# A change to a kernel

A Trainium2 kernel in raw Bass. Each change is traced through the code before it is run; then its result is given, and at the end why.

## The reference

~~~python
import numpy as np
import jax
import jax.numpy as jnp
def _softmax(x, axis=-1):
    return jax.nn.softmax(x, axis=axis)
def _gelu(x):
    return jax.nn.gelu(x, approximate=True)
def _silu(x):
    return jax.nn.silu(x)
def _sigmoid(x):
    return jax.nn.sigmoid(x)
def _layernorm(x, axis=-1, eps=1e-05):
    m = jnp.mean(x, axis=axis, keepdims=True)
    v = jnp.var(x, axis=axis, keepdims=True)
    return (x - m) / jnp.sqrt(v + eps)
def _scatter_add(tgt, idx, src, axis=0):
    return tgt.at[idx].add(src)
def _segment_sum(src, seg, n):
    return jax.ops.segment_sum(src, seg, n)
kernel_name = 'mk_adaln_d1_jaxref_r2_3463e7'
def setup_inputs(seed: int=0):
    np.random.seed(seed)
    _w = jnp.asarray
    def _L0_attn_setup():
        import jax, jax.numpy as jnp
        import numpy as np
        D_MODEL = 512
        N_HEAD = 16
        SEG = 128
        HEAD_DIM = D_MODEL // N_HEAD
        SCALE = 1.0 / HEAD_DIM ** 0.5
        key = jax.random.key(seed)
        ks = jax.random.split(key, 9)
        B, L, D = (4, 2048, D_MODEL)
        s = 1.0 / np.sqrt(D)
        x = jax.random.normal(ks[0], (B, L, D), dtype=jnp.float32)
        Wq = jax.random.uniform(ks[1], (D, D), jnp.float32, -s, s)
        bq = jax.random.uniform(ks[2], (D,), jnp.float32, -s, s)
        Wk = jax.random.uniform(ks[3], (D, D), jnp.float32, -s, s)
        bk = jax.random.uniform(ks[4], (D,), jnp.float32, -s, s)
        Wv = jax.random.uniform(ks[5], (D, D), jnp.float32, -s, s)
        bv = jax.random.uniform(ks[6], (D,), jnp.float32, -s, s)
        Wo = jax.random.uniform(ks[7], (D, D), jnp.float32, -s, s)
        bo = jax.random.uniform(ks[8], (D,), jnp.float32, -s, s)
        return {'x': x, 'Wq': Wq, 'bq': bq, 'Wk': Wk, 'bk': bk, 'Wv': Wv, 'bv': bv, 'Wo': Wo, 'bo': bo}
    _L0_attn_in = _L0_attn_setup()
    def _L0_ffn_setup():
        import jax, jax.numpy as jnp
        import numpy as np
        B, S, D, H, E = (8, 1024, 512, 2048, 16)
        key = jax.random.key(seed)
        ks = jax.random.split(key, 4)
        sd = 1.0 / np.sqrt(D).astype(np.float32)
        sh = 1.0 / np.sqrt(H).astype(np.float32)
        return {'x': jax.random.normal(ks[0], (B, S, D), jnp.float32), 'Wg': jax.random.normal(ks[1], (D, E), jnp.float32) * sd, 'bg': jnp.zeros((E,), jnp.float32), 'W1': jax.random.normal(ks[2], (E, D, H), jnp.float32) * sd, 'b1': jnp.zeros((E, H), jnp.float32), 'W2': jax.random.normal(ks[3], (E, H, D), jnp.float32) * sh, 'b2': jnp.zeros((E, D), jnp.float32)}
    _L0_ffn_in = _L0_ffn_setup()
    _L0_c = _w((lambda *s: np.random.randn(*s).astype(np.float32) * 0.05)(4, 512))
    _L0_wmod = _w((lambda *s: np.random.randn(*s).astype(np.float32) * 0.05)(512, 6 * 512) * 512 ** (-0.5))
    _d = {'L0_attn_x': _L0_attn_in['x'], 'L0_attn_Wq': _L0_attn_in['Wq'], 'L0_attn_bq': _L0_attn_in['bq'], 'L0_attn_Wk': _L0_attn_in['Wk'], 'L0_attn_bk': _L0_attn_in['bk'], 'L0_attn_Wv': _L0_attn_in['Wv'], 'L0_attn_bv': _L0_attn_in['bv'], 'L0_attn_Wo': _L0_attn_in['Wo'], 'L0_attn_bo': _L0_attn_in['bo'], 'L0_ffn_Wg': _L0_ffn_in['Wg'], 'L0_ffn_bg': _L0_ffn_in['bg'], 'L0_ffn_W1': _L0_ffn_in['W1'], 'L0_ffn_b1': _L0_ffn_in['b1'], 'L0_ffn_W2': _L0_ffn_in['W2'], 'L0_ffn_b2': _L0_ffn_in['b2'], 'L0_c': _L0_c, 'L0_wmod': _L0_wmod}
    _x0 = _d['L0_attn_x']
    _d['L0_attn_x'] = jax.random.normal(jax.random.fold_in(jax.random.key(seed), 1), (4, 2048, 512), dtype=_x0.dtype)
    del _x0
    return _d
def reference(L0_attn_x, L0_attn_Wq, L0_attn_bq, L0_attn_Wk, L0_attn_bk, L0_attn_Wv, L0_attn_bv, L0_attn_Wo, L0_attn_bo, L0_ffn_Wg, L0_ffn_bg, L0_ffn_W1, L0_ffn_b1, L0_ffn_W2, L0_ffn_b2, L0_c, L0_wmod):
    def _L0_attn_ref(x, Wq, bq, Wk, bk, Wv, bv, Wo, bo):
        import jax, jax.numpy as jnp
        import numpy as np
        D_MODEL = 512
        N_HEAD = 16
        SEG = 128
        HEAD_DIM = D_MODEL // N_HEAD
        SCALE = 1.0 / HEAD_DIM ** 0.5
        B, L, D = x.shape
        n_seg = L // SEG
        xs = x.reshape(B, n_seg, SEG, D)
        Q = jnp.einsum('bnsd,ed->bnse', xs, Wq) + bq
        K = jnp.einsum('bnsd,ed->bnse', xs, Wk) + bk
        V = jnp.einsum('bnsd,ed->bnse', xs, Wv) + bv
        scores = jnp.einsum('bnse,bnte->bnst', Q, K) * SCALE
        attn = jax.nn.softmax(scores, axis=-1)
        local = jnp.einsum('bnst,bnte->bnse', attn, V)
        summ = xs[:, :, 0, :]
        Qg = jnp.einsum('bnd,ed->bne', summ, Wq) + bq
        Kg = jnp.einsum('bnd,ed->bne', summ, Wk) + bk
        Vg = jnp.einsum('bnd,ed->bne', summ, Wv) + bv
        scores_g = jnp.einsum('bne,bme->bnm', Qg, Kg) * SCALE
        attn_g = jax.nn.softmax(scores_g, axis=-1)
        global_out = jnp.einsum('bnm,bme->bne', attn_g, Vg)
        out = local + global_out[:, :, None, :]
        out = out.reshape(B, L, D)
        return jnp.einsum('bld,ed->ble', out, Wo) + bo
    def _L0_ffn_ref(x, Wg, bg, W1, b1, W2, b2):
        import jax, jax.numpy as jnp
        import numpy as np
        B, S, D, H, E = (8, 1024, 512, 2048, 16)
        d = x.shape[-1]
        xf = x.reshape(-1, d)
        n_tok = xf.shape[0]
        n_exp = Wg.shape[1]
        cap = -(-n_tok // n_exp)
        score = jax.nn.softmax(xf @ Wg + bg, axis=-1)
        gate = jnp.max(score, axis=-1)
        idx = jnp.argmax(score, axis=-1)
        onehot = jax.nn.one_hot(idx, n_exp, dtype=jnp.int32)
        pos = jnp.sum((jnp.cumsum(onehot, axis=0) - 1) * onehot, axis=-1)
        keep = pos < cap
        safe_pos = jnp.where(keep, pos, cap - 1)
        buf = jnp.zeros((n_exp, cap, d), x.dtype).at[idx, safe_pos].add(jnp.where(keep[:, None], xf, 0.0))
        h = jax.nn.relu(jnp.einsum('ecd,edh->ech', buf, W1) + b1[:, None, :])
        y = jnp.einsum('ech,ehd->ecd', h, W2) + b2[:, None, :]
        out = y[idx, safe_pos] * gate[:, None]
        out = jnp.where(keep[:, None], out, 0.0)
        return out.reshape(x.shape)
    x = L0_attn_x
    mod = (_silu(L0_c) @ L0_wmod).reshape(L0_c.shape[0], 6, 1, -1)
    sa, ca, ga, sb, cb, gb = (mod[:, 0], mod[:, 1], mod[:, 2], mod[:, 3], mod[:, 4], mod[:, 5])
    ga = (2 * (ga >= 0) - 1) * jnp.maximum(jnp.abs(ga), 0.25)
    gb = (2 * (gb >= 0) - 1) * jnp.maximum(jnp.abs(gb), 0.25)
    h = _layernorm(x, axis=-1) * (1 + ca) + sa
    x = x + ga * _L0_attn_ref(h, L0_attn_Wq, L0_attn_bq, L0_attn_Wk, L0_attn_bk, L0_attn_Wv, L0_attn_bv, L0_attn_Wo, L0_attn_bo)
    h = _layernorm(x, axis=-1) * (1 + cb) + sb
    x = x + gb * _L0_ffn_ref(h, L0_ffn_Wg, L0_ffn_bg, L0_ffn_W1, L0_ffn_b1, L0_ffn_W2, L0_ffn_b2)
    return x
_drawn_inputs = setup_inputs
def setup_inputs(seed=0):
    import zlib
    import numpy as np
    out = dict(_drawn_inputs(seed))
    spreads = {'L0_ffn_bg': (0.0, 0.466), 'L0_ffn_b1': (0.0, 0.8), 'L0_ffn_b2': (0.0, 0.8)}
    factors = {'L0_attn_bq': 25.503, 'L0_attn_bk': 64.0, 'L0_attn_bv': 6.748, 'L0_attn_bo': 7.74}
    for name, (base, spread) in spreads.items():
        noise = np.random.default_rng([zlib.crc32(name.encode()), seed]).standard_normal(out[name].shape)
        drawn = base * np.exp(spread * noise) if base else spread * noise
        out[name] = jnp.asarray(drawn.astype(out[name].dtype))
    for name, factor in factors.items():
        out[name] = (out[name] * factor).astype(out[name].dtype)
    return out
~~~

## The kernel

This version passes the check below. Parts that the changes do not touch are left out, as marked.

~~~python
from contextlib import ExitStack
import concourse.bass as bass
from concourse import mybir
F32 = mybir.dt.float32
F32R = mybir.dt.float32r
BF16 = mybir.dt.bfloat16
I32 = mybir.dt.int32
ACT = mybir.ActivationFunctionType
ALU = mybir.AluOpType
AX_X = mybir.AxisListType.X
P = 128
GS = 4
ROWS = GS * P
# ... lines 14 to 21 left out
class Group:
    def __init__(self, half, par):
        self.half, self.par, self.n = half, par, half * 2 + par
    def plus(self, k):
        q = self.par + k
        return Group(self.half + q // 2, q % 2)
def build_block(nc, x, wq, bq, wk, bk, wv, bv, wo, bo, wg, bg, w1, b1, w2, b2, cond, wmod, out):
    NBATCH, L, D = x.shape
    T = NBATCH * L
    KC = D // P
    NG = T // ROWS
    GPB = L // ROWS
    NSEG = T // P
    E = wg.shape[1]
    H = w1.shape[2]
    CAP = -(-T // E)
# ... lines 38 to 40 left out
    assert D == 512 and ROWS == 512 and CAP == ROWS and KC == 4 and HC == 4 and NSEG == 64 and NB % 2 == 0
    x_rows = x.rearrange("b l d -> (b l) d")
    out_rows = out.rearrange("b l d -> (b l) d")
# ... lines 44 to 50 stand in the diff
    limit = nc.sbuf_usable_end
    sizes = {F32: 4, F32R: 4, BF16: 2, I32: 4}
    cursor = [base]
# ... lines 54 to 59 left out
    def keep(name, shape, dt):
        t, end = at(name, shape, dt, cursor[0])
        cursor[0] = end + (-end) % 32
        return t
    def region(kilobytes):
        start = cursor[0]
        cursor[0] += kilobytes * KB
        assert cursor[0] <= limit
        return start
    def over(start, *tensors):
        made = []
        for name, shape, dt in tensors:
            t, start = at(name, shape, dt, start)
            made.append(t)
        return made
    ident = keep("ident", [P, P], F32)
    tri = keep("tri", [P, P], BF16)
    ones = keep("ones", [P, P], BF16)
    seg_sel = keep("seg_sel", [P, GS, P], BF16)
    grows = [keep(f"grows{i}", [P, D], BF16) for i in range(2)]
    QUAD = P // KC
    wg_s = keep("wg_s", [P, KC, QUAD], F32)
    b1_col = keep("b1_col", [P, E * H // P], F32)
    tokids = keep("tokids", [P, NSEG], I32)
    eidx = keep("eidx", [P, GS, E], F32)
    bg_bc = keep("bg_bc", [P, E], F32)
    mod_col = keep("mod_col", [P, 2, KC, NBATCH], F32)
    u_col = keep("u_col", [P, KC], F32)
    bias_col = keep("bias_col", [P, 3 * KC], F32)
    qc_bc = keep("qc_bc", [P, NBATCH], F32)
    half_neg = keep("half_neg", [P, GS], F32)
    count = keep("count", [P, E], BF16)
    over_tile = keep("over_tile", [P, GS, GS - 1], F32)
    tile_ends = keep("tile_ends", [P, GS, GS - 1], F32)
    expert_rows = keep("expert_rows", [1, E + 1], I32)
    onehot = keep("onehot", [P, GS, E], BF16)
    lg, lg_d, lg_v, lg_e, lg_r = (keep(f"lg{i}", [P, GS, E], F32) for i in range(5))
    osum = keep("osum", [P, E], F32)
    per_tok = keep("per_tok", [P, 24, GS], F32)
    (LG_MX, V_MIN, RANK, OVER, SLOT_A, SLOT_B, TILE, LG_SUM, MX, MXC, NEGB, PSUMS, PREC, VE1, MN1, RS1, NR1,
     VE2, MN2, RS2, NR2, QC, QCS, QRAW) = (per_tok[:, i, :] for i in range(24))
    stats = [keep(f"stats{i}", [P, GS, 6], F32) for i in range(2)]
    mv = [keep(f"mv{i}", [P, GS, 2], F32) for i in range(2)]
    slot_i = [keep(f"slot_i{i}", [P, GS], I32) for i in range(2)]
    pay = [keep(f"pay{i}", [P, GS, 2], I32) for i in range(2)]
    sc_t = keep("sc_t", [P, KC, NBATCH], F32)
    bk_cols = keep("bk_cols", [P, KC, NBATCH], F32)
# ... lines 107 to 113 stand in the diff
    r_m, r_v, r_xa, r_ht, r_split, r_xr = (region(16) for _ in range(6))
    r_gt, r_u, r_h2, r_h2t, r_p = region(8), region(16), region(16), region(8), region(6)
    r_tab, r_raw0 = region(32), region(8)
    full = [P, KC, D]
    m_hi, m_lo = over(r_m, ("m_hi", full, F32R), ("m_lo", full, F32R))
    v_hi, v_lo = over(r_v, ("v_hi", full, F32R), ("v_lo", full, F32R))
    xa = over(r_xa, ("xa0", full, F32), ("xa1", full, F32))
    ht = over(r_ht, ("ht0", full, F32), ("ht1", full, F32))
    ht_hi, ht_lo = over(r_split, ("ht_hi", full, F32R), ("ht_lo", full, F32R))
    xr = over(r_xr, ("xr0", full, F32), ("xr1", full, F32))
    gt, = over(r_gt, ("gt", full, F32))
# ... lines 125 to 133 stand in the diff
    wv_s, wo_s = over(r_u, ("wv_s", full, F32), ("wo_s", full, F32))
    m_f = over(cursor[0], *((f"m_f{c}", [P, D], F32) for c in range(KC - 1)))
    wo_t, = over(r_h2t, ("wo_t", full, F32))
    vo_f, = over(r_raw0, ("vo_f", full, F32))
    wm_a, = over(r_xa + 8 * KB, ("wm_a", full, F32))
    wm_b, = over(r_ht + 8 * KB, ("wm_b", full, F32))
    wm_c, wm_d = over(r_xr, ("wm_c", full, F32), ("wm_d", full, F32))
    wm_s = [wm_a, wm_b, wm_d, wm_c, wm_b, wm_d]
    modr, sc_rows = over(r_h2, ("modr", [NBATCH, 7, D], F32), ("sc_rows", [NBATCH, D], F32))
    g_x, g_a, g_b = over(r_p, ("g_x", [NSEG, D], F32), ("g_a", [NSEG, D], F32), ("g_b", [NSEG, D], F32))
    b1_rows, bo_row, bqk, hg_t = over(r_tab, ("b1_rows", [P, 2, P], F32), ("bo_row", [1, D], F32),
                                      ("bqk", [NBATCH, 2, D], F32), ("hg_t", [P, KC, NSEG], F32))
    g_split, brow, u_row, gg_t = over(r_tab + 8 * KB, ("g_split", [NSEG, 3, D], BF16), ("brow", [1, D], F32),
                                      ("u_row", [1, D], F32), ("gg_t", [P, KC, NSEG], F32))
    sg, pg, pg_t, table_init, sc_tmp, bias_rows, g_c, m_f3 = over(
        r_tab + 16 * KB, ("sg", [NSEG, NSEG], F32), ("pg", [NSEG, P], F32),
        ("pg_t", [NSEG, NSEG], F32), ("table_init", [P, E * CAP // P, 2], I32),
        ("sc_tmp", [NBATCH, D], F32), ("bias_rows", [3 * KC, P], F32),
        ("g_c", [NSEG, D], F32), ("m_f3", [P, D], F32))
# ... lines 153 to 160 stand in the diff
    w2_hi[0], w2_lo[0] = over(r_split, ("w2_hi0", full, F32R), ("w2_lo0", full, F32R))
    w2_hi[1], w2_lo[1] = over(r_xr, ("w2_hi1", full, F32R), ("w2_lo1", full, F32R))
    h1_f, = over(r_ht + 8 * KB, ("h1_f", full, F32))
    xh, = over(r_gt, ("xh", full, F32))
    bt_hi, bt_lo = over(r_u, ("bt_hi", full, F32R), ("bt_lo", full, F32R))
    h1_hi, h1_lo = [None] * 2, [None] * 2
    h1_hi[0], h1_lo[0] = over(r_h2, ("h1_hi0", full, F32R), ("h1_lo0", full, F32R))
    xo, = over(r_h2t, ("xo", full, F32))
    b2_bc, table, tok_f, batch_f, gb_index = over(
        r_p, ("b2_bc", [P, D], F32), ("table", [P, E, GS, 2], I32), ("tok_f", [P, E * GS], F32),
        ("batch_f", [P, 4, E * GS], F32), ("gb_index", [P, E * GS], I32))
    h1_hi[1], h1_lo[1], gb_rows, yo = over(
        r_tab, ("h1_hi1", full, F32R), ("h1_lo1", full, F32R), ("gb_rows", full, F32),
        ("yo", full, F32))
# ... lines 175 to 177 left out
    y_bank, h_bank = banks[:4], banks[4:]
    def sem(name):
        return stack.enter_context(nc.semaphore(name))
# ... lines 181 to 186 stand in the diff
    wm_in = [sem(f"wm_in{i}") for i in range(6)]
    wg_in, bg_in, bo_in, bqk_in, b1_in = (sem(f"{k}_in") for k in ("wg", "bg", "bo", "bqk", "b1"))
    pro_full, pro_evac = sem("pro_full"), sem("pro_evac")
# ... lines 190 to 209 left out
    pt_full, pt_hi_done, pt_split, av_full, av_taken = (sem(k) for k in (
        "pt_full", "pt_hi_done", "pt_split", "av_full", "av_taken"))
    x2_ready, ln2_step, ln2_ready, ln2_rstd, xn2_done, h2_scaled, h2_ready = (sem(k) for k in (
# ... lines 213 to 227 stand in the diff
        "w1_hi_done", "w1_split", "w2_hi_done", "w2_split"))
    rows_cleared, xo_in, b2_in = sem("rows_cleared"), sem("xo_in"), sem("b2_in")
    xh_in = [sem(f"xh_in{j}") for j in range(GS)]
    bt_full, bt_hi_done, bt_split = sem("bt_full"), sem("bt_hi_done"), sem("bt_split")
# ... lines 232 to 234 left out
    sp_passed, pe_passed, act_passed, dve_passed, pool_passed = (sem(f"{k}_passed") for k in (
        "sp", "pe", "act", "dve", "pool"))
    def wait_past(eng, s, n):
        if not isinstance(n, int) or n > 0:
            eng.wait_ge(s, n)
    def stand_alone(eng, passed):
        eng.sem_inc(passed, 1)
# ... lines 242 to 250 left out
     PRO_END) = (0, 4, 5, 6, 7, 8, 11, 15, 16, 21, 22, 23, 25, 26, 27, 28, 30, 31, 33)
    MODS = (9, 10, 20, 24, 29, 32)
    def pro_bank(q):
# ... lines 254 to 260 stand in the diff
        elif b == 1:
            wait_past(eng, y_full, GS * e)
        else:
# ... lines 264 to 266 left out
    def _(sp):
        def w_rows(w):
            return w.rearrange("(c p) n -> p c n", p=P)
        def group_rows(rows, g):
            return rows[bass.ds(g.n * ROWS, ROWS), :].rearrange("(s p) d -> p s d", p=P)
        def load_x(g):
            sp.dma_start(xa[g.par][:], group_rows(x_rows, g)).then_inc(x_in[g.par], 16)
# ... lines 274 to 280 left out
        def load_wmod(m):
            sp.dma_start(wm_s[m][:], wmod[:, m * D:(m + 1) * D].rearrange("(c p) n -> p c n", p=P)) \
# ... lines 283 to 285 left out
        for i, b in enumerate((bq, bk)):
            sp.dma_start(bqk[:, i, :], b.rearrange("(a d) -> a d", a=1).to_broadcast([NBATCH, D])).then_inc(bqk_in, 16)
# ... lines 288 to 290 left out
        sp.dma_start(bo_row[:], bo.rearrange("(a d) -> a d", a=1)).then_inc(bo_in, 16)
        sp.dma_start(bg_bc[:], bg.rearrange("(a d) -> a d", a=1).to_broadcast([P, E])).then_inc(bg_in, 16)
        sp.dma_start(b1_rows[:], b1.rearrange("e (c p) -> (e c) p", p=P).rearrange("(t r) p -> r t p", r=P)) \
# ... lines 294 to 301 stand in the diff
        load_wmod(SB)
        sp.wait_ge(pro_full, MODS[SA] + 1)
# ... lines 304 to 309 stand in the diff
        sp.wait_ge(vc_stored, 32)
        def spread(row, n):
            return mod_dram[:, row, :].unsqueeze(0).to_broadcast([n, NBATCH, D])
        for b in range(NBATCH):
            seg = slice(b * (NSEG // NBATCH), (b + 1) * (NSEG // NBATCH))
            sp.dma_start(g_b[seg, :], mod_dram[b:b + 1, VC, :].to_broadcast([NSEG // NBATCH, D])).then_inc(vcg_in, 16)
            sp.dma_start(q_const_g[seg, :], qc_dram[b:b + 1, :].to_broadcast([NSEG // NBATCH, 1])).then_inc(qcg_in, 16)
        sp.dma_start(vc_tab[:], spread(VC, P)).then_inc(tab_in, 16)
        sp.dma_start(qc_bc[:], qc_dram.rearrange("b a -> a b").to_broadcast([P, NBATCH])).then_inc(qc_in, 16)
# ... lines 319 to 326 left out
        sp.dma_start(ga_tab[:], spread(GA, P)).then_inc(late_tab_in, 16)
        sp.wait_ge(g_stored, 16)
# ... lines 329 to 335 stand in the diff
                load_x(i.plus(2))
            if cur:
                wait_past(sp, av_full, 4 * i.n - 4)
                sp.dma_start(grows[i.par][0:3 * GS, :], global_dram[bass.ds(i.n * 3 * GS, 3 * GS), :]) \
                    .then_inc(grows_in[i.par], 16)
                if not isinstance(i.n, int) or i.n >= 2:
                    sp.wait_ge(xn2_done, 4 * i.n - 4)
                    stand_alone(sp, sp_passed)
                    sp.wait_ge(x2_stored[i.par], 16 * i.half)
                sp.dma_start(xr[i.par][:], group_rows(x_rows, i)).then_inc(xr_in[i.par], 16)
            if prev:
# ... lines 347 to 361 stand in the diff
            sp.dma_start(raw[2 * par + 1][:], w2_block(n)).then_inc(w2_in[par], 16)
        w1_flat = w1.rearrange("e d h -> (e d) h")
        w2_flat = w2.rearrange("e h d -> (e h) d")
        def w1_block(n):
            e, b = n
            return w1_flat[bass.ds(e * D, D), b * HB:(b + 1) * HB].rearrange("(c p) h -> p c h", p=P)
        def w2_block(n):
            e, b = n
            return w2_flat[bass.ds(e * H + b * HB, HB), :].rearrange("(c p) d -> p c d", p=P)
        sp.wait_ge(s_full, NG)
        sp.wait_ge(qc_raw, 4 * NG)
# ... lines 373 to 381 stand in the diff
        sp.dma_start(b2_bc[:], b2[0:1, :].to_broadcast([P, D])).then_inc(b2_in, 16)
        def expert(e, first, last):
            for b in range(NB):
                n = e * NB + b
                ahead = (e, b + 2) if b + 2 < NB else (e + 1, b + 2 - NB)
                if not (last and b + 2 >= NB):
                    sp.wait_ge(w1_split, n + 1)
# ... lines 389 to 394 stand in the diff
                    sp.dma_start(b2_bc[:], b2[bass.ds(e, 1), :].to_broadcast([P, D])).then_inc(b2_in, 16)
        expert(0, True, False)
        with sp.Fori(1, E - 1) as e:
            expert(e, False, False)
        expert(E - 1, False, True)
        for par in range(2):
            sp.wait_ge(x2_stored[par], 16 * (NG // 2))
# ... lines 402 to 404 left out
    def _(pe):
# ... lines 406 to 553 left out
        def iteration(i, cur, prev, prev2, nxt, prev3):
# ... lines 555 to 560 left out
            if prev2:
                pe.wait_ge(h2_ready, 4 * p2.n + 4)
                if not cur:
                    pe.wait_ge(u_split, 4 * NG)
# ... lines 565 to 585 left out
            if prev:
                pe.wait_ge(u_split, 4 * p1.n + 4)
                pe.wait_ge(pt_split, p1.n + 1)
                pe.wait_ge(grows_in[p1.par], 16 * (p1.half + 1))
# ... lines 590 to 647 left out
        def filled_tiles(rows, tile, passed_over=lambda: None, between=lambda: None):
# ... lines 649 to 658 left out
        def gathered_transpose(e, rows):
            wait_past(pe, relu_done, 4 * NB * e)
            def tile(j):
                pe.wait_ge(xh_in[j], 16 * (e + 1))
                for k in range(KC):
                    last = pe.transpose(h_bank[k][:, chunk(j)], xh[:, j, chunk(k)], ident[:])
                    if j == 0:
                        last.then_inc(bt_full, 1)
# ... lines 667 to 691 left out
        def results(e, b, rows, between=lambda: None):
# ... lines 693 to 710 left out
        def first_expert():
            rows = rows_of(0)
# ... lines 713 to 718 left out
        def expert(e):
            rows = rows_of(e)
# ... lines 721 to 736 left out
        pe.wait_ge(pos_full, NG)
        pe.wait_ge(route, RT * NG)
# ... lines 739 to 746 left out
    def _(act):
# ... lines 748 to 884 left out
        def w2_high(n, e, b):
            act.wait_ge(w2_in[b % 2], 16 * (NB // 2 * e + b // 2 + 1))
            results_done(act, e, b)
            act.activation(w2_hi[b % 2][:], raw[2 * (b % 2) + 1][:], ACT.Copy).then_inc(w2_hi_done, 1)
        def relu(e, b, j):
# ... lines 890 to 894 left out
            stand_alone(act, act_passed)
            bias = b1_col[:, bass.ds(e * (H // P) + b * HC + j, 1)]
            act.activation(h1_hi[b % 2][:, j, :], h_bank[j][:, :], ACT.Relu, bias=bias)
            act.activation(h1_f[:, j, :], h_bank[j][:, :], ACT.Relu, bias=bias).then_inc(relu_done, 1)
        def gate_rows(e):
            act.wait_ge(gate_ready, e + 1)
            act.wait_ge(gb_in, 16 * GS * (e + 1))
            for j in range(GS):
                act.activation(gb_rows[:, j, :], gb_rows[:, j, :], ACT.Copy, scale=gate_x[:, j:j + 1]) \
                    .then_inc(gb_gated, 1)
        def rows_high(e):
            for k in range(KC):
                act.wait_ge(bt_full, 4 * e + k + 1)
# ... lines 908 to 922 left out
        with act.Fori(1, E - 1) as e:
# ... lines 924 to 926 left out
    @block.vector
    def _(dve):
# ... lines 929 to 934 stand in the diff
        dve.memset(pg[:], 0.0).then_inc(init_made, 1)
        dve.memset(half_neg[:], -0.5).then_inc(init_made, 1)
        dve.memset(one_row[:], 1.0).then_inc(init_made, 1)
        dve.wait_ge(init_made, DVE_MADE)
# ... lines 939 to 944 left out
        def layer_stats(g, rows, step, ready, per_step, st, mvt, ve, mn, used, parts=P, segs=GS):
            used()
            for s in range(segs):
                dve.bn_stats(st[0:parts, s, :], rows[:, s, :]).then_inc(step, 1)
            dve.wait_ge(step, per_step * g + segs)
            stand_alone(dve, dve_passed)
# ... lines 951 to 955 left out
        def stats1(g):
            dve.wait_ge(x_in[g.par], 16 * (g.half + 1))
# ... lines 958 to 968 left out
        layer_stats(0, g_x[:].unsqueeze(1), gsum_step, gsum_stats, 0, stats[1], mv[1], VE2, MN2, lambda: None, NSEG, 1)
# ... lines 970 to 1052 left out
        def route_logits(g):
# ... lines 1054 to 1058 left out
            dve.tensor_tensor(lg[:], lg[:], bg_bc[:].unsqueeze(1).to_broadcast(tok4), ALU.add).then_inc(route, 1)
# ... lines 1060 to 1062 left out
            dve.tensor_tensor(lg_d[:], lg[:], LG_MX.unsqueeze(2).to_broadcast(tok4), ALU.subtract).then_inc(route, 1)
# ... lines 1064 to 1069 left out
            dve.tensor_tensor(onehot[:], lg_v[:], V_MIN.unsqueeze(2).to_broadcast(tok4), ALU.is_equal) \
                .then_inc(route, 1)
        def route_slots(g):
# ... lines 1073 to 1080 left out
            dve.tensor_scalar(OVER, RANK, float(CAP), float(NO_TOKEN), ALU.is_ge, ALU.mult).then_inc(route, 1)
            dve.tensor_tensor(over_tile[:], RANK.unsqueeze(2).to_broadcast([P, GS, GS - 1]), tile_ends[:], ALU.is_ge) \
# ... lines 1083 to 1089 left out
            dve.scalar_tensor_tensor(out=SLOT_B, in0=V_MIN, scalar=float(CAP), in1=SLOT_A, op0=ALU.mult, op1=ALU.add) \
                .then_inc(route, 1)
            dve.wait_ge(route, r + 13)
            dve.scalar_tensor_tensor(out=SLOT_A, in0=TILE, scalar=1.0 - GS * P, in1=SLOT_B, op0=ALU.mult, op1=ALU.add) \
# ... lines 1094 to 1099 stand in the diff
            dve.tensor_tensor(count[:], count[:], osum[:], ALU.add).then_inc(route, 1)
            dve.wait_ge(route_exp, g.n + 1)
            dve.reduce_sum(LG_SUM, lg_e[:], AX_X).then_inc(route, 1)
            dve.wait_ge(route, r + 18)
            dve.reciprocal(pay[g.par][:, :, 1].bitcast(F32), LG_SUM).then_inc(route, 1)
            dve.tensor_copy(pay[g.par][:, :, 0], tokids[:, bass.ds(g.n * GS, GS)]).then_inc(route, 1)
        def iteration(i, cur, prev, prev2, nxt, prev3):
            n = i.n
            p1, p2, p3 = i.plus(-1), i.plus(-2), i.plus(-3)
            if prev:
# ... lines 1110 to 1119 left out
            if prev:
# ... lines 1121 to 1123 left out
                dve.tensor_tensor(prob[:], prob[:], PREC.unsqueeze(2).to_broadcast([P, GS, P]), ALU.mult) \
                    .then_inc(prob_ready, 1)
            if nxt:
                stats1(i.plus(1))
            if prev:
# ... lines 1129 to 1131 left out
            if prev3:
                route_slots(p3)
            if prev:
# ... lines 1135 to 1141 stand in the diff
                    dve.tensor_tensor(h2[p1.par][:, s, :], big[s][:, :],
                                      ga_tab[:, bass.ds(batch_of(p1), 1), :].rearrange("p b d -> p (b d)"), ALU.mult) \
                        .then_inc(av_taken, 1)
                    dve.wait_ge(av_taken, 4 * p1.n + s + 1)
                    dve.tensor_tensor(xr[p1.par][:, s, :], xr[p1.par][:, s, :], h2[p1.par][:, s, :], ALU.add) \
# ... lines 1147 to 1150 left out
            if prev and not cur:
                for s in range(LAST_POOL_SEG):
                    rows = h2[p1.par][:, s, :]
                    dve.wait_ge(xn2_done, 4 * p1.n + s + 1)
                    dve.tensor_tensor(rows, rows, cb_tab[:, batch_of(p1), :], ALU.mult).then_inc(last_scaled, 1)
                    dve.wait_ge(last_scaled, s + 1)
                    dve.tensor_tensor(rows, rows, sb_tab[:, batch_of(p1), :], ALU.add).then_inc(h2_ready, 1)
            if cur:
# ... lines 1159 to 1164 left out
            if nxt:
                split_rows(i.plus(1))
        def split_w1(n, e, b):
            dve.wait_ge(w1_in[b % 2], 16 * (NB // 2 * e + b // 2 + 1))
            wait_past(dve, h1_full, 4 * n - 4)
            dve.tensor_copy(w1_hi[b % 2][:], raw[2 * (b % 2)][:]).then_inc(w1_hi_done, 1)
            dve.wait_ge(w1_hi_done, n + 1)
            dve.tensor_tensor(w1_lo[b % 2][:], raw[2 * (b % 2)][:], w1_hi[b % 2][:].bitcast(F32), ALU.subtract) \
# ... lines 1173 to 1184 left out
        iteration(Group(NG // 2, 0), False, True, True, False, True)
        iteration(Group(NG // 2, 1), False, False, True, False, True)
        iteration(Group(NG // 2 + 1, 0), False, False, False, False, True)
        def w2_low(n, b):
            dve.wait_ge(w2_hi_done, n + 1)
            dve.tensor_tensor(w2_lo[b % 2][:], raw[2 * (b % 2) + 1][:], w2_hi[b % 2][:].bitcast(F32), ALU.subtract) \
# ... lines 1191 to 1198 left out
        def rows_low(e):
            for k in range(KC):
                dve.wait_ge(bt_hi_done, 4 * e + k + 1)
                dve.tensor_tensor(bt_lo[:, k, :], h_bank[k][:, :], bt_hi[:, k, :].bitcast(F32), ALU.subtract) \
                    .then_inc(bt_split, 1)
        def result_rows(e, finish=False):
            if finish:
                dve.wait_ge(gb_gated, 4 * e + GS)
                dve.wait_ge(xo_in, 16 * GS * (e + 1))
            for i in range(GS):
# ... lines 1209 to 1214 left out
                if finish:
                    dve.wait_ge(y_taken, q + 1)
                    dve.tensor_tensor(yo[:, j, :], yo[:, j, :], gb_rows[:, j, :], ALU.mult).then_inc(y_scaled, 1)
                    dve.wait_ge(y_scaled, q + 1)
# ... lines 1219 to 1229 stand in the diff
        for b in range(2, NBATCH + 1):
            dve.wait_ge(index_step, b)
            dve.scalar_tensor_tensor(out=batch_f[:, b - 1, :], in0=tok_f[:], scalar=float(L * b),
                                     in1=batch_f[:, b - 2, :], op0=ALU.is_ge, op1=ALU.add).then_inc(index_step, 1)
        dve.wait_ge(index_step, NBATCH + 1)
# ... lines 1235 to 1251 stand in the diff
                elif not last:
                    split_w1(n + 1, e + 1, 0)
                for j in range(1, HC):
# ... lines 1255 to 1258 left out
                if b == 2:
                    if not first:
                        for j in range(GS):
                            dve.wait_ge(y_sent[j], 16 * e)
                        dve.wait_ge(gb_gated, 4 * e)
                        stand_alone(dve, dve_passed)
                    dve.tensor_copy(tok_x[:], tok[:, bass.ds(GS * e, GS), 0]).then_inc(tok_x_ready, 1)
                    dve.tensor_copy(tok_g[:], gb_index[:, bass.ds(GS * e, GS)]).then_inc(tok_x_ready, 1)
                    dve.tensor_copy(gate_x[:], tok[:, bass.ds(GS * e, GS), 1].bitcast(F32)).then_inc(gate_ready, 1)
            if not last:
                rows_low(e + 1)
        expert(0, True, False)
        expert(1, False, False)
        with dve.Fori(2, E - 1) as e:
# ... lines 1273 to 1276 left out
    def _(pool):
# ... lines 1278 to 1298 left out
        pool.wait_ge(init_made, DVE_MADE)
# ... lines 1300 to 1305 left out
        def normalise1(g):
            inverse_root(g.n, ln1_ready, ln1_rstd, VE1, MN1, RS1, NR1)
            pool.wait_ge(ln1_rstd, 2 * g.n + 2)
            stand_alone(pool, pool_passed)
# ... lines 1310 to 1320 left out
        pool.wait_ge(gsum_masked, 1)
        pool.affine_select(out=blocks, in_=blocks, compare_op=ALU.is_ge, fill=FAR_BELOW, base=NSEG // NBATCH - 1,
# ... lines 1323 to 1330 stand in the diff
                                        oob_is_err=False).then_inc(scattered[g.par], 16)
        def iteration(i, prev, nxt, prev3):
            p1 = i.plus(-1)
            b = batch_of(p1)
            if nxt:
                normalise1(i.plus(1))
            if prev3:
                scatter(i.plus(-3))
            if prev:
                inverse_root(p1.n, ln2_ready, ln2_rstd, VE2, MN2, RS2, NR2)
                if isinstance(i.n, int) and i.n == 1:
                    pool.wait_ge(late_tab_in, 48)
                last_group = isinstance(p1.n, int) and p1.n == NG - 1
                first_seg = LAST_POOL_SEG if last_group else 0
                for s in range(first_seg, GS):
                    rows = h2[p1.par][:, s, :]
                    pool.wait_ge(xn2_done, 4 * p1.n + s + 1)
                    stand_alone(pool, pool_passed)
                    pool.tensor_tensor(rows, rows, cb_tab[:, bass.ds(b, 1), :].rearrange("p b d -> p (b d)"), ALU.mult) \
                        .then_inc(h2_scaled, 1)
                    pool.wait_ge(h2_scaled, 4 * p1.n + s + 1 - first_seg)
                    stand_alone(pool, pool_passed)
                    pool.tensor_tensor(rows, rows, sb_tab[:, bass.ds(b, 1), :].rearrange("p b d -> p (b d)"), ALU.add) \
                        .then_inc(h2_ready, 1)
# ... lines 1355 to 1358 left out
        with pool.Fori(2, NG // 2 - 1) as half:
            for par in range(2):
                iteration(Group(half, par), True, True, True)
        iteration(Group(NG // 2 - 1, 0), True, True, True)
        iteration(Group(NG // 2 - 1, 1), True, False, True)
        iteration(Group(NG // 2, 0), True, False, True)
        iteration(Group(NG // 2, 1), False, False, True)
        iteration(Group(NG // 2 + 1, 0), False, False, True)
        def gather(rows, source, tokens, done, n=T):
            for j in range(GS - 1, -1, -1):
# ... lines 1369 to 1379 stand in the diff
            stand_alone(pool, pool_passed)
            gather(gb_rows, mod_dram.rearrange("b r d -> (b r) d"), tok_g, gb_in, NBATCH * 7)
            gather(xo, out_rows, tok_x, xo_in)
        def finish_rows(e):
            pool.wait_ge(xo_in, 16 * GS * (e + 1))
            for i in range(GS):
                q, j = 4 * e + i, GS - 1 - i
                if not (isinstance(e, int) and e == E - 1):
                    pool.wait_ge(gb_gated, 4 * e + j + 1)
# ... lines 1389 to 1393 left out
                stand_alone(pool, pool_passed)
                pool.indirect_dma_start(out=out_rows, out_offset=bass.IndirectOffsetOnAxis(tok_x[:, j:j + 1], 0),
# ... lines 1396 to 1410 stand in the diff
        gather_x(E - 1)
        finish_rows(E - 1)
# ... lines 1413 to 1416 left out
def kernel(**inputs):
# ... lines 1418 to 1423 left out
    for name in _INS:
        a = _np.ascontiguousarray(inputs[name])
        arrays[f"in_{name}_dram"] = a
        args.append(nc.dram_tensor(f"in_{name}_dram", a.shape, _mybir.dt.from_np(a.dtype), kind="ExternalInput").ap())
    shape = inputs["L0_attn_x"].shape
    out = nc.dram_tensor("out_0_dram", shape, _mybir.dt.float32, kind="ExternalOutput").ap()
# ... lines 1430 to 1432 left out
~~~

## The check

Each version is built for the chip and then run in the instruction-level simulator with its race detector on. The run must end, and the outputs must be finite and agree with the reference within bounds. A version can fail by a data race, a semaphore race, a deadlock, NaN or inf, wrong values, a read of memory that it has not written, or a refusal by the build. The simulator fills memory that was never written with NaN and refuses most reads of bytes that still belong to an earlier tile. The race detector takes semaphore waits and drains, with what follows from them, as order. Queue order serves between TensorE's matmuls and transposes, except in the row-tile case below; on another engine it does not order a compute instruction's write after an earlier compute instruction's read, whatever the distance. It also counts as data races, when nothing orders them, two engines on one PSUM bank and 32-partition quadrant, reads included; two matmuls from different row tiles of one tiling mode into one bank and quadrant; and two Pool instructions in which different Q7 cores both read or both write the same 16 partitions, the cores being counted from each operand's start partition. A wait on an engine's compute instruction covers its earlier compute instructions. Most reads of SBUF or PSUM bytes last written under another tensor's name are refused, padding included.

## Change 1, to the kernel above

~~~diff
--- before.py
+++ after.py
@@ -44,7 +44,7 @@
     mod_dram = nc.dram_tensor("mod_rows", (NBATCH, 7, D), F32, kind="Internal").ap()
     qc_dram = nc.dram_tensor("query_consts", (NBATCH, 1), F32, kind="Internal").ap()
     global_dram = nc.dram_tensor("global_rows", (NSEG * 3, D), BF16, kind="Internal").ap()
-    h2_dram = nc.dram_tensor("h2_rows", (T, D), F32, kind="Internal").ap()
+    slot_dram = nc.dram_tensor("slot_rows", (E * CAP, D), F32, kind="Internal").ap()
     table_dram = nc.dram_tensor("slot_table", (E * CAP, 2), I32, kind="Internal").ap()
     KB = 1024
     base = nc.sbuf_base + (-nc.sbuf_base) % 64
@@ -107,7 +107,6 @@
     q_const = keep("q_const", [P, 4], F32)
     q_const_g = keep("q_const_g", [NSEG, 1], F32)
     one_row = keep("one_row", [1, NSEG], F32)
-    tok_h = keep("tok_h", [P, GS], I32)
     tok_x = keep("tok_x", [P, GS], I32)
     tok_g = keep("tok_g", [P, GS], I32)
     gate_x = keep("gate_x", [P, GS], F32)
@@ -125,9 +124,11 @@
     u_hi, u_lo = over(r_u, ("u_hi", full, F32R), ("u_lo", full, F32R))
     h2 = over(r_h2, ("h2_0", full, F32), ("h2_1", full, F32))
     h2t, = over(r_h2t, ("h2t", full, F32))
+    stage, = over(r_raw0, ("stage", full, F32))
     seg_sq = [P, GS, P]
     prob, pt_hi, pt_lo = over(r_p, ("prob", seg_sq, F32), ("pt_hi", seg_sq, F32R), ("pt_lo", seg_sq, F32R))
     logit_parts, = over(cursor[0], ("logit_parts", [P, ROWS], F32))
+    no_rows, = over(cursor[0] + 6 * KB, ("no_rows", [P, D], F32))
     batch_rows = [P, NBATCH, D]
     ga_tab, cb_tab, sb_tab, vc_tab = over(r_tab, *((f"{k}_tab", batch_rows, F32) for k in ("ga", "cb", "sb", "vc")))
     wq_s, wk_s = over(r_xr, ("wq_s", full, F32), ("wk_s", full, F32))
@@ -153,8 +154,8 @@
     m_f.append(m_f3)
     qc_junk = prob[:].rearrange("p s t -> p (s t)")
     QCS2 = [QC, QCS]
-    raw = over(r_raw0, ("raw0", full, F32)) + over(r_xa, ("raw1", full, F32), ("raw2", full, F32)) \
-        + over(r_ht, ("raw3", full, F32))
+    raw = over(r_xa, ("raw0", full, F32), ("raw1", full, F32)) + over(r_ht, ("raw2", full, F32)) \
+        + over(r_raw0, ("raw3", full, F32))
     w1_hi, w1_lo, w2_hi, w2_lo = [None] * 2, [None] * 2, [None] * 2, [None] * 2
     w1_hi[0], w1_lo[0] = over(r_m, ("w1_hi0", full, F32R), ("w1_lo0", full, F32R))
     w1_hi[1], w1_lo[1] = over(r_v, ("w1_hi1", full, F32R), ("w1_lo1", full, F32R))
@@ -181,6 +182,7 @@
     made = sem("made")
     ident_made = sem("ident_made")
     init_made = sem("init_made")
+    slots_cleared = sem("slots_cleared")
     wg_cleared = sem("wg_cleared")
     cond_in, bias_in, wv_in, wo_in, summ_in = (sem(f"{k}_in") for k in ("cond", "bias", "wv", "wo", "summ"))
     wqk_in = [sem(f"wqk_in{k}") for k in range(KC)]
@@ -213,15 +215,16 @@
         "x2_ready", "ln2_step", "ln2_ready", "ln2_rstd", "xn2_done", "h2_scaled", "h2_ready"))
     last_scaled = sem("last_scaled")
     x2_stored = [sem(f"x2_stored{i}") for i in range(2)]
-    h2_stored = [sem(f"h2_stored{i}") for i in range(2)]
+    h2_staged = [sem(f"h2_staged{i}") for i in range(2)]
     h2t_full, h2t_done, parts_full, parts_out, lg_full = (sem(k) for k in (
         "h2t_full", "h2t_done", "parts_full", "parts_out", "lg_full"))
     lg_step = sem("lg_step")
     route, route_exp, pos_full = (sem(k) for k in ("route", "route_exp", "pos_full"))
     scattered = [sem(f"scattered{i}") for i in range(2)]
+    rows_sent = [sem(f"rows_sent{i}") for i in range(2)]
     count_full, rows_counted = sem("count_full"), sem("rows_counted")
-    table_in, index_step, tok_h_ready, tok_x_ready, gate_ready, gb_in, gb_gated = (sem(k) for k in (
-        "table_in", "index_step", "tok_h_ready", "tok_x_ready", "gate_ready", "gb_in", "gb_gated"))
+    table_in, index_step, tok_x_ready, gate_ready, gb_in, gb_gated = (sem(k) for k in (
+        "table_in", "index_step", "tok_x_ready", "gate_ready", "gb_in", "gb_gated"))
     w1_in = [sem(f"w1_in{i}") for i in range(2)]
     w2_in = [sem(f"w2_in{i}") for i in range(2)]
     w1_hi_done, w1_split, w2_hi_done, w2_split = (sem(k) for k in (
@@ -254,7 +257,7 @@
         return banks[q % 8 if q < MODS[GA] else 4 + q % 4]
     LAST_POOL_SEG = GS - 1
     POOL_MADE = 9
-    DVE_MADE = 8
+    DVE_MADE = 9
     def results_done(eng, e, b):
         if b == 0:
             wait_past(eng, g2_done, (NB - 1) * e)
@@ -294,8 +297,12 @@
             .then_inc(b1_in, 16)
         sp.wait_ge(wg_cleared, 1)
         sp.dma_start(wg_s[:, :, 0:E], wg.rearrange("(c p) e -> p c e", p=P)).then_inc(wg_in, 16)
-        sp.wait_ge(init_made, 2)
+        sp.wait_ge(init_made, 3)
         sp.dma_start(table_dram.rearrange("(p a) c -> p a c", p=P), table_init[:]).then_inc(table_cleared, 16)
+        def clear_slots(quarter):
+            rows = slot_dram.rearrange("(q p a) d -> q p a d", q=4, p=P)[quarter]
+            sp.dma_start(rows, no_rows[:].unsqueeze(1).to_broadcast([P, E * CAP // P // 4, D])) \
+                .then_inc(slots_cleared, 16)
         sp.wait_ge(pro_full, UROW + 1)
         load_wmod(GA)
         sp.wait_ge(pro_full, V4 + 1)
@@ -304,6 +311,8 @@
         load_x(Group(0, 1))
         sp.wait_ge(pro_full, MODS[CA] + 1)
         load_wmod(CB)
+        clear_slots(0)
+        clear_slots(1)
         sp.wait_ge(mod_fixed, 1)
         sp.dma_start(mod_dram[:, VC, :], modr[:, VC, :]).then_inc(vc_stored, 16)
         sp.dma_start(qc_dram, q_const[0:NBATCH, 0:1]).then_inc(vc_stored, 16)
@@ -329,7 +338,7 @@
         sp.dma_start(cb_tab[:], spread(CB, P)).then_inc(late_tab_in, 16)
         sp.wait_ge(table_cleared, 16)
         sp.dma_start(sb_tab[:], spread(SB, P)).then_inc(late_tab_in, 16)
-        def iteration(i, cur, prev, load2):
+        def iteration(i, cur, prev, prev2, load2):
             if load2:
                 sp.wait_ge(t1_full, 4 * i.n + 4)
                 sp.wait_ge(qc_raw, 4 * i.n + 4)
@@ -347,15 +356,24 @@
                 g = i.plus(-1)
                 sp.wait_ge(x2_ready, 4 * g.n + 4)
                 sp.dma_start(group_rows(out_rows, g), xr[g.par][:]).then_inc(x2_stored[g.par], 16)
+            if prev2:
+                g, before = i.plus(-2), i.plus(-3)
+                if not isinstance(i.n, int) or i.n >= 3:
+                    sp.wait_ge(rows_sent[before.par], 16 * GS * (before.half + 1))
                 sp.wait_ge(h2_ready, 4 * g.n + 4)
-                sp.dma_start(group_rows(h2_dram, g), h2[g.par][:]).then_inc(h2_stored[g.par], 16)
-        iteration(Group(0, 0), True, False, True)
-        iteration(Group(0, 1), True, True, True)
-        with sp.Fori(1, NG // 2 - 1) as half:
+                stand_alone(sp, sp_passed)
+                sp.dma_start(stage[:], h2[g.par][:]).then_inc(h2_staged[g.par], 16)
+        iteration(Group(0, 0), True, False, False, True)
+        clear_slots(2)
+        iteration(Group(0, 1), True, True, False, True)
+        clear_slots(3)
+        iteration(Group(1, 0), True, True, True, True)
+        iteration(Group(1, 1), True, True, True, True)
+        with sp.Fori(2, NG // 2 - 1) as half:
             for par in range(2):
-                iteration(Group(half, par), True, True, True)
+                iteration(Group(half, par), True, True, True, True)
         for n in range(NG - 2, NG):
-            iteration(Group(n // 2, n % 2), True, True, False)
+            iteration(Group(n // 2, n % 2), True, True, True, False)
         def load_w1(n, par):
             sp.dma_start(raw[2 * par][:], w1_block(n)).then_inc(w1_in[par], 16)
         def load_w2(n, par):
@@ -373,9 +391,16 @@
         load_w1((0, 0), 0)
         load_w2((0, 0), 0)
         load_w1((0, 1), 1)
+        iteration(Group(NG // 2, 0), False, True, False, False)
+        sp.wait_ge(rows_sent[1], 16 * GS * (NG // 2 - 1))
         load_w2((0, 1), 1)
-        iteration(Group(NG // 2, 0), False, True, False)
-        sp.wait_ge(h2_ready, 4 * NG)
+        def load_xh(e):
+            rows = slot_dram[bass.ds(e * CAP, CAP), :].rearrange("(p j) d -> p j d", j=GS)
+            for j in range(GS - 1, -1, -1):
+                sp.dma_start(xh[:, j, :], rows[:, j, :]).then_inc(xh_in[j], 16)
+        for par in range(2):
+            sp.wait_ge(rows_sent[par], 16 * GS * (NG // 2))
+        load_xh(0)
         for par in range(2):
             sp.wait_ge(scattered[par], 16 * GS * (NG // 2))
         sp.dma_start(table[:], table_dram.rearrange("(e p j) c -> p e j c", p=P, j=GS)).then_inc(table_in, 16)
@@ -389,6 +414,10 @@
                     load_w1(ahead, b % 2)
                     sp.wait_ge(w2_split, n + 1)
                     load_w2(ahead, b % 2)
+                if b == 0 and not last:
+                    sp.wait_ge(bt_full, 4 * e + 4)
+                    stand_alone(sp, sp_passed)
+                    load_xh(e + 1)
                 if b == 1 and not first:
                     sp.wait_ge(y_taken, 4 * e)
                     stand_alone(sp, sp_passed)
@@ -929,6 +958,7 @@
         dve.memset(wg_s[:], 0.0).then_inc(wg_cleared, 1)
         dve.memset(table_init[:, :, 0:1], NO_TOKEN).then_inc(init_made, 1)
         dve.memset(table_init[:, :, 1:2], 0).then_inc(init_made, 1)
+        dve.memset(no_rows[:], 0.0).then_inc(init_made, 1)
         dve.memset(count[:], 0.0).then_inc(init_made, 1)
         dve.memset(grows[0][:], 0.0).then_inc(init_made, 1)
         dve.memset(grows[1][:], 0.0).then_inc(init_made, 1)
@@ -1094,6 +1124,7 @@
                 .then_inc(route, 1)
             dve.wait_ge(route, r + 14)
             wait_past(dve, scattered[g.par], 16 * GS * g.half)
+            wait_past(dve, rows_sent[g.par], 16 * GS * g.half)
             dve.tensor_scalar(slot_i[g.par][:], SLOT_A, float(E * CAP), None, ALU.add).then_inc(route, 1)
             dve.tensor_reduce(osum[:], onehot[:].rearrange("p s e -> p e s"), AX_X, ALU.add).then_inc(route, 1)
             dve.wait_ge(route, r + 16)
@@ -1135,7 +1166,7 @@
                 if isinstance(n, int) and n == 1:
                     dve.wait_ge(late_tab_in, 48)
                 if not isinstance(n, int) or n >= 3:
-                    dve.wait_ge(h2_stored[p1.par], 16 * p1.half)
+                    dve.wait_ge(h2_staged[p1.par], 16 * p1.half)
                 dve.wait_ge(xr_in[p1.par], 16 * (p1.half + 1))
                 for s in range(GS):
                     dve.wait_ge(av_full, 4 * p1.n + s + 1)
@@ -1219,11 +1250,10 @@
                     dve.tensor_tensor(yo[:, j, :], yo[:, j, :], xo[:, j, :], ALU.add).then_inc(y_ready, 1)
         dve.wait_ge(count_full, 1)
         dve.tensor_copy(expert_rows[:, 0:E], pos_bank[0:1, 0:E]).then_inc(rows_counted, 1)
-        dve.memset(xh[:], 0.0).then_inc(rows_cleared, 1)
         split_w1(0, 0, 0)
+        rows_low(0)
         dve.wait_ge(table_in, 16)
         tok = table[:].rearrange("p e j c -> p (e j) c")
-        dve.tensor_copy(tok_h[:], tok[:, 0:GS, 0]).then_inc(tok_h_ready, 1)
         dve.tensor_copy(tok_f[:], tok[:, :, 0]).then_inc(index_step, 1)
         dve.wait_ge(index_step, 1)
         dve.tensor_scalar(batch_f[:, 0, :], tok_f[:], float(L), None, ALU.is_ge).then_inc(index_step, 1)
@@ -1235,17 +1265,11 @@
         dve.tensor_scalar(gb_index[:], batch_f[:, NBATCH - 1, :], 7.0, float(GB), ALU.mult, ALU.add) \
             .then_inc(index_step, 1)
         dve.wait_ge(index_step, NBATCH + 2)
-        rows_low(0)
         dve.memset(xo[:], 0.0).then_inc(rows_cleared, 1)
         dve.memset(gb_rows[:], 0.0).then_inc(rows_cleared, 1)
         def expert(e, first, last):
             for b in range(NB):
                 n = NB * e + b
-                if b == 0 and not last:
-                    for j in range(GS):
-                        dve.wait_ge(xh_in[j], 16 * (e + 1))
-                    stand_alone(dve, dve_passed)
-                    dve.tensor_copy(tok_h[:], tok[:, bass.ds(GS * (e + 1), GS), 0]).then_inc(tok_h_ready, 1)
                 split_hidden(e, b, 0)
                 if b + 1 < NB:
                     split_w1(n + 1, e, b + 1)
@@ -1323,8 +1347,20 @@
                            pattern=[[NSEG // NBATCH, NBATCH], [0, NSEG // NBATCH]], channel_multiplier=-1) \
             .then_inc(gsum_masked, 1)
         def scatter(g):
+            if isinstance(g.n, int) and g.n == 0:
+                pool.wait_ge(slots_cleared, 16 * 4)
+            late = isinstance(g.n, int) and g.n >= NG - 2
             pool.wait_ge(route, RT * g.n + RT)
+            if late:
+                pool.wait_ge(h2_ready, 4 * g.n + 4)
+            else:
+                pool.wait_ge(h2_staged[g.par], 16 * (g.half + 1))
             stand_alone(pool, pool_passed)
+            for s in range(GS):
+                rows = h2[g.par] if late else stage
+                pool.indirect_dma_start(out=slot_dram, out_offset=bass.IndirectOffsetOnAxis(slot_i[g.par][:, s:s + 1], 0),
+                                        in_=rows[:, s, :], in_offset=None, bounds_check=E * CAP - 1,
+                                        oob_is_err=False).then_inc(rows_sent[g.par], 16)
             for s in range(GS):
                 pool.indirect_dma_start(out=table_dram, out_offset=bass.IndirectOffsetOnAxis(slot_i[g.par][:, s:s + 1], 0),
                                         in_=pay[g.par][:, s, :], in_offset=None, bounds_check=E * CAP - 1,
@@ -1369,11 +1405,6 @@
                 pool.indirect_dma_start(out=rows[:, j, :], out_offset=None, in_=source,
                                         in_offset=bass.IndirectOffsetOnAxis(tokens[:, j:j + 1], 0), bounds_check=n - 1,
                                         oob_is_err=False).then_inc(done[j] if isinstance(done, list) else done, 16)
-        def gather_h(e):
-            wait_past(pool, bt_full, 4 * e)
-            pool.wait_ge(tok_h_ready, e + 1)
-            stand_alone(pool, pool_passed)
-            gather(xh, h2_dram, tok_h, xh_in)
         def gather_x(e):
             pool.wait_ge(tok_x_ready, 2 * e + 2)
             wait_past(pool, y_scaled, 4 * e)
@@ -1396,15 +1427,10 @@
                                         in_=yo[:, j, :], in_offset=None, bounds_check=T - 1, oob_is_err=False) \
                     .then_inc(y_sent[j], 16)
         for par in range(2):
-            pool.wait_ge(h2_stored[par], 16 * (NG // 2))
             pool.wait_ge(x2_stored[par], 16 * (NG // 2))
-        pool.wait_ge(rows_cleared, 1)
-        gather_h(0)
-        gather_h(1)
-        pool.wait_ge(rows_cleared, 3)
+        pool.wait_ge(rows_cleared, 2)
         gather_x(0)
         with pool.Fori(1, E - 1) as e:
-            gather_h(e + 1)
             finish_rows(e - 1)
             gather_x(e)
         finish_rows(E - 2)
~~~

### Trace

1. The diff, hunk by hunk.
   - `h2_dram` becomes `slot_dram`, (8192, 512) F32.
   - `tok_h` goes.
   - `stage` is laid on `r_raw0`, and `no_rows` at `cursor[0] + 6 * KB`.
   - `raw[0..3]` move to xa0, xa1, ht0 and `r_raw0`.
   - Semaphores `slots_cleared` and `rows_sent[2]` are new, `h2_staged` replaces `h2_stored`, and `tok_h_ready` goes. `DVE_MADE` is 9.
   - SP waits `init_made` 3, issues four `clear_slots`, stages h2 two groups late, and defines `load_xh`.
   - DVE gains the `no_rows` memset and a `rows_sent` wait. It loses the `xh` memset, the `tok_h` copies and the loop waiting on `xh_in[j]`. `rows_low(0)` moves up.
   - Pool's `scatter` also sends h2 rows; `gather_h` goes.

2. Space. The regions are 96+54+40 = 190 KiB = 194560 bytes. The `keep` tensors, each rounded to 32, add up as follows:
   - through `grows`: 4096
   - `wg_s` to `bg_bc`: 2112, total 6208
   - `mod_col` to `count`: 352, total 6560
   - `over_tile`, `tile_ends`, `expert_rows`, `onehot`: 352, total 6912
   - `lg`, `osum`, `per_tok`: 1728, total 8640
   - `stats` to `pay`: 384, total 9024
   - the rest: 64+64+32+32+256+96 = 544, total 9568

   Recounting `mod_col` to `count`: 128+32+64+32+32+32 = 320, so the sum is 9536. With `no_rows` ending 8192 past the cursor the total is 212288 bytes above `base`. The Trainium skill gives about 208 KiB = 212992 usable. This fits by several hundred bytes; `base` is not printed.

3. `no_rows` against neighbours. `m_f` covers cursor+0 to +6 KiB and `logit_parts` +0 to +2 KiB, so +6 to +8 KiB is private. The DVE increments of `init_made` are two for `table_init`, then `no_rows`, `count`, two `grows`, `pg`, `half_neg`, `one_row`: nine. SP's wait for 3 covers the third. `clear_slots` views 8192 rows as 4 x 128 x 16, and the source broadcast is [128,16,512]. Pool waits `slots_cleared` 64 before scatter 0, which is the total of the four DMAs. Closed.

4. Staging, NG = 16. SP iteration n stages group n-2, from n=2 (group 0) to n=15 (group 13). Could `stage` be overwritten while Pool's DMAs read it? At n=3, `before` is group 0, and the wait is `rows_sent[0]` >= 64, all four scatters. At n=8, `before` is group 5 (par 1, half 2), with wait 192. At n=15, `before` is group 12, with wait 448. Closed by `sp.wait_ge(rows_sent[before.par], 16 * GS * (before.half + 1))`.

5. Does DVE overwrite h2 before its staging? In iteration 3, p1 is group 2 and the wait is `h2_staged[0]` >= 16: group 0. In iteration 16, p1 is group 15 and the wait is `h2_staged[1]` >= 112: groups 1,3,...,13, seven stagings. Closed.

6. Is there a cycle? DVE iteration n needs SP iteration n-1. That needs `x2_ready` of group n-2 (DVE n-1), `rows_sent` of n-4 (Pool n-1) and `h2_ready` of n-3 (Pool n-2). Pool iteration n-1's scatter of n-4 needs staging in SP n-2. All dependencies point to earlier iterations. `slot_i` reuse waits for group g-2, sent in Pool iteration g+1, against DVE iteration g+3. Closed.

7. The late groups. Pool iterations 16, 17 and 18 scatter 13, 14 and 15; only 14 and 15 are late and read h2 directly, after `h2_ready` 60 and 64. Could group 15's DVE increments meet the wait of 60? They follow `xn2_done` of group 15, which should need Pool's `ln2_rstd` for 15, issued after Pool's group 14 work; the ACT lines between are left out. `h1_hi0` and `h1_lo0` reuse h2's bytes, but expert 0's relu needs `xh_in`, which follows both `rows_sent` totals of 512. Closed by the SP loop before `load_xh(0)`.

8. `raw`. `load_w2((0, 1), 1)` writes `r_raw0` after `rows_sent[1]` >= 448. Group 13 is the last user of `stage`, and 16*4*7 = 448. Group 15's sends cannot make up that count, because its `slot_i` waits for the same 448. The xa and ht0 loads follow `s_full` and `qc_raw` totals. Closed on the printed waits.

9. Layout. The table is read as `(e p j)`, and `load_xh` reads `(p j)` within expert e. Both place slot e*512+4p+j at partition p, tile j. Empty rows are zero from `clear_slots`. Each load writes all of `xh`, so the memset is not needed. Closed.

10. Reloading `xh`. `load_xh(e+1)` issues four DMAs, j = 3,2,1,0, into `xh[:, j, :]` after `sp.wait_ge(bt_full, 4 * e + 4)`. That orders them after the transposes' reads. What orders them after the writes of `load_xh(e)`? Each has its own semaphore `xh_in[j]`. The printed waiter is `pe.wait_ge(xh_in[j], 16 * (e + 1))` inside `tile(j)`, and `tile` is the kind of body `filled_tiles(rows, tile, ...)` runs by the expert's row count. `bt_full` is raised only at `j == 0`. For an expert with at most 384 rows, tile 3 would be passed over, so nothing printed waits on `xh_in[3]`.

11. What did the old kernel have? DVE ran `for j in range(GS): dve.wait_ge(xh_in[j], 16 * (e + 1))` before `tok_h_ready`, and Pool waited on that before the next gather. Every tile's load, filled or not, was waited for. The change deletes that loop and puts nothing on SP in its place.

12. Could issue order on SP close it? The Trainium skill states that two DMAs through the same engine and queue are not ordered and only a completion semaphore is. Could the load of j=0 cover j=3? They are separate DMAs and `xh_in[0]` counts only its own; whether that is enough stays open.

13. Could `passed_over` wait on `xh_in[j]`? The body of `filled_tiles` and its call here are left out. The default is an empty lambda. `bt_full` is raised on j == 0 only, so the transpose needs no count kept up for missing tiles. The deleted DVE loop made such a wait superfluous. This remains an open door.

14. Does such an expert occur? 8192 tokens are spread over 16 experts at a mean of exactly 512, with `L0_ffn_bg` spread 0.466 and random gating. Some experts should fall below 384. For such an e, the writes of `load_xh(e)` and `load_xh(e+1)` to `xh[:, 3, :]` are unordered. Later, PE waits for 16*(e+2) on `xh_in[3]`. The write conflict comes before that wait.

15. The rest. `rows_low(0)` before `table_in` needs `bt_hi_done`, which rests on `load_xh(0)`, issued before the table load; no cycle shows. `rows_cleared` now totals 2, and Pool waits 2.

16. Weighing. Staging, slot order and clearing hold. The deleted `xh_in` waits leave passed-over tiles' loads unordered with the next expert's load into the same SBUF bytes. A write-write data race is met first. The reservations are the unprinted `filled_tiles` and the thin space margin.

Verdict before the run: it fails with a data race (chance of passing: 27 in 100).

### Result

The version passed the check.

## Why change 1 passed

A near version produced NaN or inf:

~~~text
NonfiniteError: slot_rows has 28672 nan elements, 43.75%
~~~

From that version to this one:

~~~diff
--- before.py
+++ after.py
@@ -129,4 +129,5 @@
     prob, pt_hi, pt_lo = over(r_p, ("prob", seg_sq, F32), ("pt_hi", seg_sq, F32R), ("pt_lo", seg_sq, F32R))
     logit_parts, = over(cursor[0], ("logit_parts", [P, ROWS], F32))
+    no_rows, = over(cursor[0] + 6 * KB, ("no_rows", [P, D], F32))
     batch_rows = [P, NBATCH, D]
     ga_tab, cb_tab, sb_tab, vc_tab = over(r_tab, *((f"{k}_tab", batch_rows, F32) for k in ("ga", "cb", "sb", "vc")))
@@ -182,4 +183,5 @@
     ident_made = sem("ident_made")
     init_made = sem("init_made")
+    slots_cleared = sem("slots_cleared")
     wg_cleared = sem("wg_cleared")
     cond_in, bias_in, wv_in, wo_in, summ_in = (sem(f"{k}_in") for k in ("cond", "bias", "wv", "wo", "summ"))
@@ -256,5 +258,5 @@
     LAST_POOL_SEG = GS - 1
     POOL_MADE = 9
-    DVE_MADE = 8
+    DVE_MADE = 9
     def results_done(eng, e, b):
         if b == 0:
@@ -296,6 +298,10 @@
         sp.wait_ge(wg_cleared, 1)
         sp.dma_start(wg_s[:, :, 0:E], wg.rearrange("(c p) e -> p c e", p=P)).then_inc(wg_in, 16)
-        sp.wait_ge(init_made, 2)
+        sp.wait_ge(init_made, 3)
         sp.dma_start(table_dram.rearrange("(p a) c -> p a c", p=P), table_init[:]).then_inc(table_cleared, 16)
+        def clear_slots(quarter):
+            rows = slot_dram.rearrange("(q p a) d -> q p a d", q=4, p=P)[quarter]
+            sp.dma_start(rows, no_rows[:].unsqueeze(1).to_broadcast([P, E * CAP // P // 4, D])) \
+                .then_inc(slots_cleared, 16)
         sp.wait_ge(pro_full, UROW + 1)
         load_wmod(GA)
@@ -306,4 +312,6 @@
         sp.wait_ge(pro_full, MODS[CA] + 1)
         load_wmod(CB)
+        clear_slots(0)
+        clear_slots(1)
         sp.wait_ge(mod_fixed, 1)
         sp.dma_start(mod_dram[:, VC, :], modr[:, VC, :]).then_inc(vc_stored, 16)
@@ -357,5 +365,7 @@
                 sp.dma_start(stage[:], h2[g.par][:]).then_inc(h2_staged[g.par], 16)
         iteration(Group(0, 0), True, False, False, True)
+        clear_slots(2)
         iteration(Group(0, 1), True, True, False, True)
+        clear_slots(3)
         iteration(Group(1, 0), True, True, True, True)
         iteration(Group(1, 1), True, True, True, True)
@@ -949,4 +959,5 @@
         dve.memset(table_init[:, :, 0:1], NO_TOKEN).then_inc(init_made, 1)
         dve.memset(table_init[:, :, 1:2], 0).then_inc(init_made, 1)
+        dve.memset(no_rows[:], 0.0).then_inc(init_made, 1)
         dve.memset(count[:], 0.0).then_inc(init_made, 1)
         dve.memset(grows[0][:], 0.0).then_inc(init_made, 1)
@@ -1337,4 +1348,6 @@
             .then_inc(gsum_masked, 1)
         def scatter(g):
+            if isinstance(g.n, int) and g.n == 0:
+                pool.wait_ge(slots_cleared, 16 * 4)
             late = isinstance(g.n, int) and g.n >= NG - 2
             pool.wait_ge(route, RT * g.n + RT)
~~~

The riskiest place is the new whole-tile load. The scatter writes only slots that received a token, while `load_xh` reads all of `rows[:, j, :]`. `clear_slots` keeps this right. Its four quarters of 2048 rows cover all 8192 slots with zeros from `no_rows`, which `sp.wait_ge(init_made, 3)` orders after its memset. `pool.wait_ge(slots_cleared, 16 * 4)` lets the first row scatter start only when all four clears have landed, so a late clear cannot erase a token's row.

The near version lacks the buffer, clears and wait. Its message fits one 128-row load: 128 x 512 = 65536 elements, and 28672 is 56 rows of 512, or 43.75%. Likely this is a `load_xh` tile with 56 slots that no token filled. The check's NaN fill of unwritten memory decides the case, and the message shows it for `slot_rows`. The old kernel needed no such clearing of rows: it gathered by token from a fully written `h2_dram`, over an `xh` that `dve.memset(xh[:], 0.0)` had zeroed.

Staging is kept safe by `sp.wait_ge(rows_sent[before.par], 16 * GS * (before.half + 1))`. The run reported no race between successive `xh` loads. For a passed-over tile, the reason for that part stays open here.

On a chip. No chip run of this version is shown, and a pass in the simulator leaves that open.

The trace in hindsight. Step 14 went wrong, and step 16 made it the verdict. Step 10 rightly found that the only printed wait on these semaphores is `pe.wait_ge(xh_in[j], 16 * (e + 1))` inside `tile(j)`, and step 11 holds as well. Steps 14 and 16 went further and stated that the loads of a passed-over tile are unordered. Yet `def filled_tiles(rows, tile, passed_over=lambda: None, between=lambda: None)` prints a hook for exactly those tiles, so the absence of a wait was never established.

Step 13 saw the hook, then argued it away with "The deleted DVE loop made such a wait superfluous". A wait being unnecessary before does not show that it is missing. Step 14 also supposed an expert below 384 rows, without a count. The deleted DVE loop was a fair thing to question, but it supported an open doubt, not the leading forecast.

Steps 3 and 9 named the clears and their wait correctly. Step 2 first wrote 352 for `mod_col` to `count`. Its own correction to 320, total 9536, recounts correctly on the printed tensors.

To carry over. When loads of whole tiles replace gathers by token, check that every slot no token fills is written first, and that the clears land before the scatters. Keep a doubt about a removed wait open when the printed signature has a hook for the skipped case.
